# A change to a kernel

A Trainium2 kernel in raw Bass. Each change is traced through the code before it is run; then its result is given, and at the end why.

## The inputs

From the reference program:

~~~python
kernel_name = 'mk_perceiver_d1_seqx_r4_1b18ce'
~~~

The reference program's inputs, by name, type and shape:

~~~text
x: float32 [16, 64, 256]
ctx_1024: float32 [16, 1601, 256]
L0_xattn_Wq: float32 [256, 256]
L0_xattn_bq: float32 [256]
L0_xattn_Wk: float32 [256, 256]
L0_xattn_bk: float32 [256]
L0_xattn_Wv: float32 [256, 256]
L0_xattn_bv: float32 [256]
L0_xattn_Wo: float32 [256, 256]
L0_xattn_bo: float32 [256]
L0_attn_W_in: float32 [1160, 256]
L0_attn_W_conv: float32 [512, 1, 4]
L0_attn_b_conv: float32 [512]
L0_attn_A_log: float32 [8, 64, 64]
L0_attn_D: float32 [8, 64]
L0_attn_dt_bias: float32 [8]
L0_attn_norm_w: float32 [512]
L0_attn_W_out: float32 [256, 512]
L0_ffn_Ws1: float32 [256, 1024]
L0_ffn_bs1: float32 [1024]
L0_ffn_Ws2: float32 [512, 256]
L0_ffn_bs2: float32 [256]
L0_ffn_We1: float32 [12, 256, 1536]
L0_ffn_be1: float32 [12, 1536]
L0_ffn_We2: float32 [12, 768, 256]
L0_ffn_be2: float32 [12, 256]
L0_ffn_Wr: float32 [256, 12]
L0_ffn_br: float32 [12]
~~~

## The kernel

This version passes the check below. Parts that the changes do not touch are left out, as marked.

~~~python
from contextlib import ExitStack
import numpy as np
import concourse.bass as bass
from concourse import mybir
F32 = mybir.dt.float32
F32R = mybir.dt.float32r
BF16 = mybir.dt.bfloat16
U32 = mybir.dt.uint32
ALU = mybir.AluOpType
ACT = mybir.ActivationFunctionType
AX_X = mybir.AxisListType.X
P = 128
NB, L, D = 16, 64, 256
TOK = NB * L
TT = TOK // P
KD = D // P
LN_EPS = 1e-5
S = 1601
H, DH = 16, 16
ROWS = [P] * (S // P) + [S % P]
NT = len(ROWS)
HC = P // DH
HQ = 4
KW = 267
KCH = [(s0, min(KW, S - s0)) for s0 in range(0, S, KW)]
S_FIRST = len(KCH) // 2 * KW
# ... lines 27 to 29 left out
SUM_LAG = 2
LAG = 3
DI, NS, NH, HD = 512, 64, 8, 64
XC = DI // P
# ... lines 34 to 37 left out
E, HR, HS = 12, 768, 512
TAU = 1.5
RTILES = (2 * TOK + E * (P - 1)) // P
BUFS = 3
class Chain:
    def __init__(self, eng, sem):
        self.eng, self.sem, self.n = eng, sem, 0
    def did(self, ins):
        self.n += 1
        ins.then_inc(self.sem, 1)
        return self.n
    def wait(self):
        self.eng.wait_ge(self.sem, self.n)
# ... lines 51 to 57 stand in the diff
        chain = ctx.enter_context(nc.semaphore("l_chain"))
        block = ctx.enter_context(nc.Block())
# ... lines 60 to 65 stand in the diff
            c = Chain(pool, made)
            c.link(pool.memset(sb["ident"][:, :], 0.0))
            c.link(pool.memset(sb["hmask"][:, :], 1.0))
            c.link(pool.memset(sb["minus_half"][:, :], -0.5))
            c.link(pool.memset(sb["zeros"][:, :], 0.0))
            c.link(pool.affine_select(out=sb["ident"][:, :], in_=sb["ident"][:, :], compare_op=ALU.not_equal,
                                     fill=1.0, base=0, pattern=[[-1, P]], channel_multiplier=1))
            c.link(pool.affine_select(out=sb["hmask"][:, :], in_=sb["hmask"][:, :], compare_op=ALU.is_ge,
                                      fill=0.0, base=0, pattern=[[-DH, HC]], channel_multiplier=1))
            c.link(pool.affine_select(out=sb["hmask"][:, :], in_=sb["hmask"][:, :], compare_op=ALU.is_ge,
                                      fill=0.0, base=DH - 1, pattern=[[DH, HC]], channel_multiplier=-1))
        @block.vector
        def _(dve):
            dve.wait_ge(made, 7)
            for i in range(HQ):
                for c in range(KD):
                    ins = nc.vector.tensor_reduce(sb["qmask"][:, c * HQ + i:c * HQ + i + 1], sb["hmask"][:, i::HQ],
                                                  AX_X, ALU.add)
            ins.then_inc(chain, 1)
def layer_norm(nc, sb, tag, xln=None):
    with ExitStack() as ctx:
# ... lines 87 to 90 left out
        if xln is None:
            xln = ctx.enter_context(nc.sbuf_tensor(f"{tag}_xln", [P, TT, D], F32))
        ps = ctx.enter_context(nc.psum_tensor(f"{tag}_ps", [P, 4, 512], F32))
        chain = ctx.enter_context(nc.semaphore(f"{tag}_chain"))
        var_ready = ctx.enter_context(nc.semaphore(f"{tag}_var_ready"))
        rstd_ready = ctx.enter_context(nc.semaphore(f"{tag}_rstd_ready"))
        xln_ready = ctx.enter_context(nc.semaphore(f"{tag}_xln_ready"))
        turned = ctx.enter_context(nc.semaphore(f"{tag}_turned"))
        copied = ctx.enter_context(nc.semaphore(f"{tag}_copied"))
        block = ctx.enter_context(nc.Block())
        @block.vector
        def _(dve):
            c = Chain(dve, chain)
            for t in range(TT):
                c.did(nc.vector.bn_stats(stats[:, t, :], sb["x"][:, t, :]))
            c.wait()
            for t in range(TT):
                c.did(nc.vector.bn_aggr(mv[:, t, :], stats[:, t, :]))
            c.wait()
            nc.vector.tensor_scalar(vare[:, :], mv[:, :, 1], LN_EPS, None, ALU.add).then_inc(var_ready, 1)
            dve.wait_ge(rstd_ready, 1)
            for t in range(TT):
                nc.vector.tensor_scalar(xln[:, t, :], sb["x"][:, t, :], mv[:, t, 0:1], rstd[:, t:t + 1],
                                        ALU.subtract, ALU.mult).then_inc(xln_ready, 1)
        @block.gpsimd
        def _(pool):
            pool.wait_ge(var_ready, 1)
            pool.tensor_tensor(rstd[:, :], vare[:, :], sb["minus_half"][:, :], ALU.pow).then_inc(rstd_ready, 1)
        @block.tensor
        def _(pe):
            for t in range(TT):
                pe.wait_ge(xln_ready, t + 1)
                if t >= 4:
                    pe.wait_ge(copied, t - 3)
                for c in range(KD):
                    ins = nc.tensor.transpose(ps[:, t % 4, c * P:(c + 1) * P], xln[:, t, c * P:(c + 1) * P],
                                              sb["ident"][:, :])
                ins.then_inc(turned, 1)
        @block.scalar
        def _(act):
            for t in range(TT):
                act.wait_ge(turned, t + 1)
                nc.scalar.copy(sb["xlnT"][:, :, t * P:(t + 1) * P],
                               ps[:, t % 4, 0:KD * P].rearrange("p (c s) -> p c s", c=KD)).then_inc(copied, 1)
def load_ssm(sp, d, m, loaded):
    w = d["w_inT"].rearrange("(c p) n -> p c n", p=P)
    bcol, ccol = 2 * DI, 2 * DI + NS
    for dst, src in ((m["wx"][:, :, :], w[:, :, DI:2 * DI]), (m["wz"][:, :, :], w[:, :, 0:DI]),
                     (m["wb"][:, :, 0:NS], w[:, :, bcol:bcol + NS]), (m["wb"][:, :, NS:P], w[:, :, bcol:bcol + NS]),
                     (m["wc"][:, :, 0:NS], w[:, :, ccol:ccol + NS]), (m["wc"][:, :, NS:P], w[:, :, ccol:ccol + NS]),
                     (m["wdt"][:, :, :], w[:, :, ccol + NS:ccol + NS + NH]),
                     (m["convw"][:, :, :], d["w_conv"]), (m["convb"][:, :], d["b_conv"]),
                     (m["dtb"][:, :], d["dt_bias"].rearrange("(h a) -> h a", a=1)), (m["A"][:, :], d["a_log"]),
                     (m["dskip"][:, :], d["dskip"]), (m["nw"][:, :], d["norm_w"]),
# ... lines 145 to 150 stand in the diff
    c.link(pool.memset(m["seldt"][:, :, :], 0.0))
    c.link(pool.memset(m["fold"][:, :, :], 0.0))
    c.link(pool.memset(m["ones"][:, :], 1.0))
    for i in range(3):
        v = m["sel"][32 * i:32 * i + 32, :, :, :]
        c.link(pool.affine_select(out=v, in_=v, compare_op=ALU.not_equal, fill=1.0, base=0,
                                  pattern=[[-2, 16], [-1, 2], [0, NS]], channel_multiplier=1))
    flat = m["fold"][:, :, :].rearrange("p j k -> p (j k)")
    for e in range(2):
        c.link(pool.memset(flat[NS * e:NS * (e + 1), e::34], 1.0))
# ... lines 161 to 175 stand in the diff
        made = ctx.enter_context(nc.semaphore("q_made"))
        block = ctx.enter_context(nc.Block())
# ... lines 178 to 196 stand in the diff
            for m in range(KD):
                for n in range(2):
                    for k in range(KD):
                        ins = nc.tensor.matmul(ps[:, 2 * m + n, :], wq[:, k, m * P:(m + 1) * P],
                                               sb["xlnT"][:, k, n * 512:(n + 1) * 512],
                                               start=(k == 0), stop=(k == KD - 1))
                    ins.then_inc(done, 1)
        @block.scalar
        def _(act):
            act.wait_ge(loaded, 32)
            nc.scalar.mul(bqs[:, :], bq[:, :], DH ** -0.5).then_inc(scaled, 1)
            act.wait_ge(scaled, 1)
            for j in range(2 * KD):
                m, n = j // 2, j % 2
                act.wait_ge(done, j + 1)
                nc.scalar.activation(q[:, m, n * 512:(n + 1) * 512], ps[:, j, :], ACT.Identity,
                                     bias=bqs[:, m:m + 1], scale=DH ** -0.5).then_inc(scaled, 1)
                act.wait_ge(scaled, j + 2)
                nc.scalar.copy(a["qTh"][:, m, n * 512:(n + 1) * 512], q[:, m, n * 512:(n + 1) * 512])\
                    .then_inc(high, 1)
        @block.vector
        def _(dve):
            for j in range(2 * KD):
                m, n = j // 2, j % 2
                dve.wait_ge(high, j + 1)
                part = a["qTh"][:, m, n * 512:(n + 1) * 512].bitcast(F32)
                nc.vector.tensor_tensor(a["qTl"][:, m, n * 512:(n + 1) * 512], q[:, m, n * 512:(n + 1) * 512],
                                        part, ALU.subtract)
def attention(nc, d, sb, a):
    with ExitStack() as ctx:
        def sbuf(name, shape, dt=F32):
# ... lines 228 to 234 stand in the diff
        mx = sbuf("mx", [P, SLOTS, H])
        vb = sbuf("vb", [P, SLOTS, D])
        half = sbuf("half", [P, H, L // 2])
# ... lines 238 to 240 left out
        vn = sbuf("vn", [P, SLOTS, D])
        otmp = sbuf("otmp", [P, KD, HQ, L])
        ps_s = [ctx.enter_context(nc.psum_tensor(f"ps_s{i}", [P, 2, 512], F32)) for i in range(2)]
# ... lines 244 to 250 stand in the diff
        kT_ready = sem("kT_ready")
        v_product = sem("v_product")
        vb_ready = sem("vb_ready")
# ... lines 254 to 266 left out
        block = ctx.enter_context(nc.Block())
# ... lines 268 to 277 left out
        def is_first(n):
            return isinstance(n, int) and n == 0
        def is_last(n):
            return isinstance(n, int) and n == NB - 1
        def before(t, par, back):
            i = (NT * par + t - back) % (2 * NT)
            return ROWS[i % NT], SLOT[i], i % 2
# ... lines 285 to 295 stand in the diff
            def spread_part(n, par, j):
                c, part = j // 2, j % 2
                src = (a["qTh"], a["qTl"])[part]
                pool.tensor_tensor(
                    qbd[par][part][:, c, :, :],
                    src[:, c, bass.ds(n * L, L)].bitcast(F32).unsqueeze(1).broadcast_to([P, HC, L]),
                    sb["hmask"][:, :].unsqueeze(2).broadcast_to([P, HC, L]), ALU.mult).then_inc(qbd_ready, 1)
            def scale_values(g, par, t):
                rows, slot, i = before(t, par, SUM_LAG)
# ... lines 305 to 312 left out
            def batch(n, par):
# ... lines 314 to 316 left out
                for t in range(NT):
                    g = n * NT + t
                    rows, slot, i = before(t, par, 0)
# ... lines 320 to 324 left out
                    pool.tensor_tensor(half[0:rows, :, :], prob[0:rows, slot, :, 0:L // 2],
                                       prob[0:rows, slot, :, L // 2:L], ALU.add).then_inc(half_ready, 1)
# ... lines 327 to 329 left out
                    pool.tensor_tensor(quarter[0:rows, i, :, :], half[0:rows, :, 0:L // 4],
                                       half[0:rows, :, L // 4:L // 2], ALU.add).then_inc(quarter_ready, 1)
# ... lines 332 to 338 left out
        def _(act):
            def keys(n, par, j):
                m, (s0, w) = j % KD, KCH[j // KD]
                act.wait_ge(k_product, n * NK + j + 1)
                nc.scalar.activation(kT[par][0][:, m, s0:s0 + w], ps_k[j % 2][:, 0:w], ACT.Identity,
                                     bias=a["bk"][:, m:m + 1]).then_inc(kh_ready, 1)
            def batch(n, par):
# ... lines 346 to 348 left out
                for t in range(NT):
                    g = n * NT + t
                    rows, slot, _ = before(t, par, 0)
                    if t >= NT - NK and not is_last(n):
                        keys(n + 1, 1 - par, t - NT + NK)
# ... lines 354 to 359 stand in the diff
            def keys(n, par, j):
                m, (s0, w) = j % KD, KCH[j // KD]
                if j % (NK // 2) == 0:
                    pe.wait_ge(ctx_loaded[par][j // (NK // 2)], (n - par) * 8 + 16)
                if not (is_first(n) and j < 2):
                    pe.wait_ge(kT_ready, n * NK + j - 1)
                for k in range(KD):
                    ins = nc.tensor.matmul(ps_k[j % 2][:, 0:w], a["wk"][:, k, m * P:(m + 1) * P],
                                           ctxT[par][:, k, s0:s0 + w], start=(k == 0), stop=(k == KD - 1))
                ins.then_inc(k_product, 1)
            def values_product(g, n, par, t, back):
                rows, slot, i = before(t, par, back)
# ... lines 372 to 383 left out
            def batch(n, par):
# ... lines 385 to 387 left out
                for t in range(NT):
                    g = n * NT + t
                    rows, slot, i = before(t, par, 0)
                    s0 = t * P
# ... lines 392 to 396 left out
                    ins.then_inc(v_product, 1)
# ... lines 398 to 408 left out
                    if t >= NT - NK and not is_last(n):
                        keys(n + 1, 1 - par, t - NT + NK)
                    if not (isinstance(g, int) and g < LAG):
                        values_product(g - LAG, n - 1 if t < LAG else n, par, t, LAG)
# ... lines 413 to 418 stand in the diff
            def sum_tile(g, par, t):
                rows, slot, i = before(t, par, SUM_LAG)
                dve.wait_ge(quarter_ready, g + 1)
                if not (isinstance(g, int) and g < 2):
                    dve.wait_ge(rz_ready, g - 1)
                nc.vector.tensor_reduce(z[0:rows, i, :], quarter[0:rows, i, :, :], AX_X, ALU.add)\
                    .then_inc(z_ready, 1)
            def invert_tile(g, par, t):
                rows, slot, i = before(t, par, SUM_LAG)
# ... lines 428 to 430 left out
                nc.vector.reciprocal(rz[0:rows, i, :], z[0:rows, i, :]).then_inc(rz_ready, 1)
            def take_output(n):
                o = ps_o[:, :].rearrange("p (c i l) -> p (c i) l", c=KD, i=HQ)
                dve.wait_ge(pv_done, n * NT + NT)
                if not is_first(n):
                    dve.wait_ge(o_read, n)
                nc.vector.tensor_tensor(
                    otmp[:, :, :, :].rearrange("p c i l -> p (c i) l"), o,
                    sb["qmask"][:, :].unsqueeze(2).broadcast_to([P, KD * HQ, L]), ALU.mult).then_inc(o_masked, 1)
# ... lines 440 to 444 left out
            def low_keys(n, par, j):
                m, (s0, w) = j % KD, KCH[j // KD]
                dve.wait_ge(kh_ready, n * NK + j + 1)
                nc.vector.scalar_tensor_tensor(out=kT[par][1][:, m, s0:s0 + w], in0=ps_k[j % 2][:, 0:w],
                                               scalar=a["bk"][:, m:m + 1],
                                               in1=kT[par][0][:, m, s0:s0 + w].bitcast(F32),
                                               op0=ALU.add, op1=ALU.subtract).then_inc(kT_ready, 1)
            def batch(n, par):
# ... lines 453 to 455 left out
                for t in range(NT):
                    g = n * NT + t
                    rows, slot, i = before(t, par, 0)
                    early = isinstance(g, int) and g < 4
                    summed = not (isinstance(g, int) and g < SUM_LAG)
                    if summed:
                        sum_tile(g - SUM_LAG, par, t)
                    dve.wait_ge(v_product, g + 1)
                    if not early:
                        dve.wait_ge(vn_ready, g - 3)
                    nc.vector.tensor_tensor(vb[0:rows, slot, :], ps_v[0:rows, 0:D], a["bv"][0:rows, :], ALU.add)\
# ... lines 467 to 471 left out
                    nc.vector.tensor_reduce(mx[0:rows, slot, :], scores, AX_X, ALU.max).then_inc(max_ready, 1)
# ... lines 473 to 475 left out
                    nc.vector.tensor_tensor(prob[0:rows, slot, :, :], scores,
                                            mx[0:rows, slot, :].unsqueeze(2).broadcast_to([rows, H, L]),
                                            ALU.subtract).then_inc(sub_ready, 1)
# ... lines 479 to 484 left out
            def tail():
                for k in range(SUM_LAG):
                    g = NB * NT - SUM_LAG + k
                    sum_tile(g, 0, k)
# ... lines 489 to 494 stand in the diff
        ps = ctx.enter_context(nc.psum_tensor("op_ps", [P, TT, 512], F32))
        biased = ctx.enter_context(nc.semaphore("op_biased"))
        done = ctx.enter_context(nc.semaphore("op_done"))
        block = ctx.enter_context(nc.Block())
        @block.tensor
        def _(pe):
            for t in range(TT):
                for c in range(KD):
                    ins = nc.tensor.matmul(ps[:, t, 0:D], a["oT"][:, c, t * P:(t + 1) * P], a["wo"][:, c, :],
                                           start=(c == 0), stop=(c == KD - 1))
                ins.then_inc(done, 1)
        @block.vector
        def _(dve):
            for t in range(TT):
                nc.vector.tensor_tensor(sb["x"][:, t, :], sb["x"][:, t, :], a["bo"][:, :], ALU.add).then_inc(biased, 1)
            for t in range(TT):
# ... lines 511 to 517 stand in the diff
        def sem(name):
            return ctx.enter_context(nc.semaphore(name))
# ... lines 520 to 526 stand in the diff
        bc_ready = sem("sp_bc_ready")
        z_ready = sem("sp_z_ready")
# ... lines 529 to 534 left out
        dt_ready = sem("sp_dt_ready")
        hi_ready = sem("sp_hi_ready")
# ... lines 537 to 543 stand in the diff
            kind, c = jobs[j]
            if kind == "dt":
# ... lines 546 to 552 left out
        def banks(j, rows=P):
            return ps[j % 4][0:rows, :, :].rearrange("p a s -> p (a s)")
        def source(s):
# ... lines 556 to 565 stand in the diff
                    if s == 0:
                        sp.dma_start(m["dt3"][NH * i:NH * (i + 1), :], part[i][0:NH, 0, :]).then_inc(moved[0], 16)
                        continue
# ... lines 569 to 576 stand in the diff
            for j, (kind, c) in enumerate(jobs):
                if j >= 4:
                    out_of(pe, j - 4)
                w = {"x": m["wx"][:, :, c * P:(c + 1) * P], "z": m["wz"][:, :, c * P:(c + 1) * P],
                     "b": m["wb"][:, :, :], "c": m["wc"][:, :, :], "dt": m["wdt"][:, :, :]}[kind]
                rows = NH if kind == "dt" else P
                for n in range(2):
                    for k in range(KD):
                        ins = nc.tensor.matmul(ps[j % 4][0:rows, n, :], w[:, k, :],
                                               sb["xlnT"][:, k, n * 512:(n + 1) * 512],
                                               start=(k == 0), stop=(k == KD - 1))
                ins.then_inc(product, 1)
        @block.scalar
        def _(act):
            def conv_first(c):
                act.wait_ge(product, c + 2)
                if c >= 2:
                    act.wait_ge(x_ready, c - 1)
                nc.scalar.activation(conv[:, c % 2, :, :].rearrange("p b l -> p (b l)"), banks(c + 1), ACT.Identity,
                                     bias=m["convb"][:, c:c + 1], scale=m["convw"][:, c, 3:4]).then_inc(conv_bias, 1)
# ... lines 597 to 600 left out
            def high(s):
# ... lines 602 to 605 left out
                if s >= 2:
                    act.wait_ge(moved[s % 2], 16 * sum(moves(r) for r in range(s % 2, s, 2)))
                nc.scalar.copy(part[0][0:rows_of(s), s % 2, :], source(s)).then_inc(hi_ready, 1)
            def middle(s):
                act.wait_ge(left_ready, s + 1)
                nc.scalar.copy(part[1][0:rows_of(s), s % 2, :], left[0:rows_of(s), s % 2, :]).then_inc(mid_ready, 1)
            act.wait_ge(loaded, SSM_LOADS * 16)
            nc.scalar.activation(m["A"][:, :], m["A"][:, :], ACT.Exp).then_inc(a_exp, 1)
            act.wait_ge(product, 1)
# ... lines 615 to 641 left out
        def _(dve):
# ... lines 643 to 654 left out
            def leave(s):
# ... lines 656 to 658 left out
                nc.vector.tensor_tensor(left[0:rows_of(s), s % 2, :], source(s), part[0][0:rows_of(s), s % 2, :],
                                        ALU.subtract).then_inc(left_ready, 1)
            def low(s):
                dve.wait_ge(mid_ready, s + 1)
                nc.vector.tensor_tensor(part[2][0:rows_of(s), s % 2, :], left[0:rows_of(s), s % 2, :],
                                        part[1][0:rows_of(s), s % 2, :], ALU.subtract).then_inc(lo_ready, 1)
            def keep(name, j):
                dve.wait_ge(product, j + 1)
# ... lines 667 to 670 left out
            nc.vector.scalar_tensor_tensor(out=dt_a[:, :, :], in0=dt_v[:, :, :], scalar=0.0, in1=dt_a[:, :, :],
                                           op0=ALU.max, op1=ALU.add).then_inc(dt_ready, 1)
# ... lines 673 to 685 left out
            keep("BT", XC + 1)
            low(3)
# ... lines 688 to 694 stand in the diff
        def sem(name):
            return ctx.enter_context(nc.semaphore(name))
        DECAYS, INPS, STATES, SEEN = 2, 4, 4, 4
        decay = sbuf("decay", [P, DECAYS, TOK])
        inp = sbuf("inp", [P, INPS, TOK])
        state = sbuf("state", [P, STATES, TOK])
        seen = sbuf("seen", [P, SEEN, TOK])
# ... lines 702 to 710 left out
        folded = sem("m_folded")
        y_skip = sem("m_y_skip")
        y_out = sem("m_y_out")
        block = ctx.enter_context(nc.Block())
# ... lines 715 to 727 left out
        def _(pe):
            def fold(c, k, g):
                q, j = order[k]
                pe.wait_ge(seen_ready, g + 1)
                if k == 0 and not isinstance(c, int):
                    pe.wait_ge(y_skip, c)
                for n in range(2):
                    ins = nc.tensor.matmul(ps_y[32 * q:32 * q + 32, n, :], m["fold"][:, j, :],
                                           seen[:, k % SEEN, n * 512:(n + 1) * 512],
# ... lines 737 to 742 stand in the diff
                    if k % 32 == 0:
                        if has(c, k, 1):
# ... lines 745 to 763 left out
        def _(act):
            def chunk(c):
                for k in range(UNITS):
                    q, j = order[k]
                    g = c * UNITS + k
                    if k % 32 == 0:
                        act.wait_ge(dt_ready, c * 2 + k // 32 + 1)
                    if has(c, k, DECAYS):
                        act.wait_ge(state_ready, g - DECAYS + 1)
                    nc.scalar.activation(decay[:, k % DECAYS, :], flat(ps_dt), ACT.Exp,
                                         scale=m["A"][:, bass.ds(c * UNITS + 16 * q + j, 1)]).then_inc(decay_ready, 1)
            chunks(act, chunk)
        @block.vector
        def _(dve):
# ... lines 778 to 784 left out
            def take_output(c):
                dve.wait_ge(folded, c * UNITS + UNITS)
                x = m["xs"][:, bass.ds(c, 1), :].rearrange("p a s -> p (a s)")
                nc.vector.scalar_tensor_tensor(out=x, in0=x, scalar=m["dskip"][:, bass.ds(c, 1)], in1=flat(ps_y),
                                               op0=ALU.mult, op1=ALU.add).then_inc(y_skip, 1)
            def gate_output(c):
# ... lines 791 to 793 left out
                nc.vector.tensor_tensor(y, x, y, ALU.mult).then_inc(y_out, 1)
# ... lines 795 to 815 left out
        def _(pool):
            def chunk(c):
                for k in range(UNITS):
                    g = c * UNITS + k
                    pool.wait_ge(state_ready, g + 1)
                    if has(c, k, SEEN):
                        pool.wait_ge(folded, g - SEEN + 1)
# ... lines 823 to 893 stand in the diff
    sp.wait_ge(cleared, 1)
    for i in range(3):
        r = 32 * i
        sp.dma_start(f["bias"][r:r + E, 0:2 * HR], d["be1"]).then_inc(f["bias_loaded"], 16)
        sp.dma_start(f["bias"][r:r + E, 2 * HR:2 * HR + D], d["be2"]).then_inc(f["bias_loaded"], 16)
        sp.dma_start(f["bias"][r + E:r + E + 1, 0:2 * HS], d["bs1"]).then_inc(f["bias_loaded"], 16)
        sp.dma_start(f["bias"][r + E:r + E + 1, 2 * HR:2 * HR + D], d["bs2"]).then_inc(f["bias_loaded"], 16)
    sp.dma_start(f["ws1"][:, :, :], d["ws1"].rearrange("(c p) n -> p c n", p=P)).then_inc(f["ws_loaded"], 16)
    sp.dma_start(f["ws2"][:, :, :], d["ws2"].rearrange("(c p) n -> p c n", p=P)).then_inc(f["ws_loaded"], 16)
def clear_biases(pool, f, cleared):
    pool.memset(f["bias"][:, :], 0.0).then_inc(cleared, 1)
def build_routing(pool, f, made):
    def iota(out, pattern, mult=0):
# ... lines 907 to 913 left out
    c.link(pool.affine_select(out=f["before"][:, :], in_=f["before"][:, :], compare_op=ALU.is_ge, fill=0.0,
                              base=-1, pattern=[[1, P]], channel_multiplier=-1))
# ... lines 916 to 919 left out
    for i in range(3):
        rows = slice(32 * i, 32 * i + 32)
# ... lines 922 to 943 stand in the diff
            return ctx.enter_context(nc.sbuf_tensor(name, shape, dt))
        def sem(name):
            return ctx.enter_context(nc.semaphore(name))
# ... lines 947 to 957 left out
        tiles = sbuf("tiles", [P, E])
# ... lines 959 to 985 left out
        chain, logits_ready = sem("e_chain"), sem("e_logits_ready")
# ... lines 987 to 999 left out
        block = ctx.enter_context(nc.Block())
# ... lines 1001 to 1025 left out
        def _(sp):
# ... lines 1027 to 1044 left out
        def _(pool):
# ... lines 1046 to 1070 left out
        def _(pe):
            def up(kind, T, turn, b, half):
                w, q = width(kind), T * 2 + half
                if kind == "shared":
                    weights, rows = f["ws1"][:, :, :], sb["xlnT"][:, :, T * P:(T + 1) * P]
                    biases, n = f["sel_shared"][:, :], 2 * HS
                else:
                    weights, rows = w1[b][:, :].rearrange("p (c n) -> p c n", c=KD), xT[b][:, :, :]
                    biases, n = sel[:, bass.ds(T - TT, 1), :].rearrange("p a s -> p (a s)"), 2 * HR
# ... lines 1080 to 1087 left out
                    nc.tensor.matmul(ps[half][:, 0:w], biases, f["biases"][:, col:col + w], start=True, stop=False)
# ... lines 1089 to 1101 left out
            def down(kind, T, turn, b, half):
                q, chunks = T * 2 + half, width(kind) // P
                if kind == "shared":
                    weights, biases = f["ws2"][:, :, :], f["sel_shared"][:, :]
                else:
                    weights = w2[b][:, :].rearrange("p (c n) -> p c n", c=HR // P)
                    biases = sel[:, bass.ds(T - TT, 1), :].rearrange("p a s -> p (a s)")
# ... lines 1109 to 1113 left out
                    nc.tensor.matmul(ps_y[:, 0:D], biases, f["biases"][:, 2 * HR:2 * HR + D], start=True, stop=False)
# ... lines 1115 to 1144 left out
                nc.tensor.matmul(ps_r, f["before"][:, :], f["taken"][:, :, :].rearrange("p t e -> p (t e)"),
                                 start=True, stop=False,
                                 skip_group_check=True)
# ... lines 1148 to 1167 left out
        def _(act):
# ... lines 1169 to 1195 left out
        def _(dve):
# ... lines 1197 to 1261 left out
            def take_y(kind, T, turn, b):
# ... lines 1263 to 1266 left out
                else:
                    if not known(turn, 1):
                        dve.wait_ge(y_stored[b], turn * 16)
                    nc.vector.tensor_copy(y[b][:, :], ps_y[:, 0:D]).then_inc(y_taken, 1)
# ... lines 1271 to 1299 left out
def perceiver_layer(nc, d):
    with ExitStack() as ctx:
        def sbuf(name, shape, dt=F32, to=ctx):
            return to.enter_context(nc.sbuf_tensor(name, shape, dt))
        sb = {"x": sbuf("x_sb", [P, TT, D]), "xlnT": sbuf("xlnT", [P, KD, TOK]), "ident": sbuf("ident", [P, P]),
# ... lines 1305 to 1312 stand in the diff
            ("wr", [P, KD, E], F32), ("br", [P, E], F32), ("experts", [P, E], F32), ("row", [P, 1], F32),
            ("part_row", [96, 1], F32), ("tile_no", [P, RTILES], F32), ("full", [P, TT], F32), ("one", [P, E], F32),
            ("before", [P, P], BF16), ("all", [P, P], BF16), ("taken", [P, TT + 1, E], BF16),
            ("sel_shared", [96, P], BF16), ("biases", [96, 2 * HR + D], BF16))})
        with ExitStack() as ssm:
            ssm_loaded = ssm.enter_context(nc.semaphore("ssm_loaded"))
            m = {n: sbuf(n, s, dt, to=ssm) for n, s, dt in (
                ("wx", [P, KD, DI], F32), ("wz", [P, KD, DI], F32), ("wb", [P, KD, P], F32), ("wc", [P, KD, P], F32),
                ("wdt", [P, KD, NH], F32), ("convw", [P, XC, 4], F32), ("convb", [P, XC], F32), ("dtb", [NH, 1], F32),
                ("A", [P, XC * UNITS], F32), ("sel", [96, 16, 2, NS], BF16), ("seldt", [3 * NH, NH, P], BF16),
# ... lines 1323 to 1332 stand in the diff
            f.update({n: sbuf(n, s, dt, to=ssm) for n, s, dt in (
                ("xln", [P, TT, D], F32), ("ws1", [P, KD, 2 * HS], F32), ("ws2", [P, HS // P, D], F32))})
            with ExitStack() as part:
# ... lines 1336 to 1344 stand in the diff
    import numpy as _np
    import concourse.bacc as _bacc
# ... lines 1347 to 1381 left out
~~~

## The check

Each version is built for the chip and then run in the instruction-level simulator with its race detector on. The run must end, and the outputs must be finite and agree with the reference within bounds. A version can fail by a data race, a semaphore race, a deadlock, NaN or inf, wrong values, a read of memory that it has not written, or a refusal by the build. The simulator fills memory that was never written with NaN and refuses most reads of bytes that still belong to an earlier tile.

## Change 1, to the kernel above

~~~diff
--- before.py
+++ after.py
@@ -51,7 +51,11 @@
     def link(self, ins):
         self.did(ins)
         self.wait()
-def load_inputs(nc, d, sb):
+def load_context(sp, d, a, n, par, h):
+    s0, s1 = ((0, S_FIRST), (S_FIRST, S))[h]
+    sp.dma_start(a["ctxT"][par][:, :, s0:s1], d["ctxT"][n].rearrange("(c p) s -> p c s", p=P)[:, :, s0:s1])\
+      .then_inc(a["ctx_loaded"][par][h], 16)
+def load_inputs(nc, d, sb, a, m, ssm_loaded, slots_cleared):
     with ExitStack() as ctx:
         loaded = ctx.enter_context(nc.semaphore("l_loaded"))
         made = ctx.enter_context(nc.semaphore("l_made"))
@@ -60,6 +64,22 @@
         @block.sync
         def _(sp):
             sp.dma_start(sb["x"][:, :, :], d["x"].rearrange("(t p) d -> p t d", p=P)).then_inc(loaded, 16)
+            sp.dma_start(a["wq"][:, :, :], d["wq"].rearrange("(c p) n -> p c n", p=P)).then_inc(a["q_loaded"], 16)
+            sp.dma_start(a["bq"][:, :], d["bq"]).then_inc(a["q_loaded"], 16)
+            sp.dma_start(a["wk"][:, :, :], d["wk"].rearrange("(c p) n -> p c n", p=P)).then_inc(a["loaded"], 16)
+            load_context(sp, d, a, 0, 0, 0)
+            for name in ("wv", "wo"):
+                sp.dma_start(a[name][:, :, :], d[name].rearrange("(c p) n -> p c n", p=P)).then_inc(a["loaded"], 16)
+            sp.dma_start(a["bk"][:, :], d["bk"]).then_inc(a["loaded"], 16)
+            sp.dma_start(a["bv"][:, :], d["bv"].partition_broadcast(P)).then_inc(a["loaded"], 16)
+            sp.dma_start(a["bo"][:, :], d["bo"].partition_broadcast(P)).then_inc(a["loaded"], 16)
+            load_context(sp, d, a, 0, 0, 1)
+            for h in range(2):
+                load_context(sp, d, a, 1, 1, h)
+            load_ssm(sp, d, m, ssm_loaded)
+            sp.wait_ge(made, 4)
+            sp.dma_start(d["x_slots"].rearrange("(t p) d -> p t d", p=P),
+                         sb["zeros"][:, :].unsqueeze(1).broadcast_to([P, RTILES, D])).then_inc(slots_cleared, 16)
             sp.wait_ge(loaded, 16)
         @block.gpsimd
         def _(pool):
@@ -145,6 +165,7 @@
                      (m["w_out"][:, :, :], d["w_outT"].rearrange("(c p) n -> p c n", p=P))):
         sp.dma_start(dst, src).then_inc(loaded, 16)
 SSM_LOADS = 14
+A_LOADS = 6
 def build_selectors(pool, m, made):
     c = Chain(pool, made)
     c.link(pool.memset(m["sel"][:, :, :, :], 0.0))
@@ -161,15 +182,12 @@
     for i in range(3):
         c.link(pool.affine_select(out=m["seldt"][:, :, :], in_=m["seldt"][:, :, :], compare_op=ALU.not_equal,
                                   fill=1.0, base=-NH * i, pattern=[[-1, NH], [0, P]], channel_multiplier=1))
-def query_projection(nc, d, sb, a, m, ssm_loaded, slots_cleared):
+def query_projection(nc, sb, a, m):
     with ExitStack() as ctx:
-        wq = ctx.enter_context(nc.sbuf_tensor("wq", [P, KD, D], F32))
-        bq = ctx.enter_context(nc.sbuf_tensor("bq", [P, KD], F32))
+        wq, bq, loaded = a["wq"], a["bq"], a["q_loaded"]
         q = ctx.enter_context(nc.sbuf_tensor("q", [P, KD, TOK], F32))
         bqs = ctx.enter_context(nc.sbuf_tensor("bqs", [P, KD], F32))
         ps = ctx.enter_context(nc.psum_tensor("q_ps", [P, 4, 512], F32))
-        loaded = ctx.enter_context(nc.semaphore("q_loaded"))
-        rest = ctx.enter_context(nc.semaphore("q_rest"))
         scaled = ctx.enter_context(nc.semaphore("q_scaled"))
         done = ctx.enter_context(nc.semaphore("q_done"))
         high = ctx.enter_context(nc.semaphore("q_high"))
@@ -178,19 +196,6 @@
         @block.gpsimd
         def _(pool):
             build_selectors(pool, m, made)
-        @block.sync
-        def _(sp):
-            sp.dma_start(wq[:, :, :], d["wq"].rearrange("(c p) n -> p c n", p=P)).then_inc(loaded, 16)
-            sp.dma_start(bq[:, :], d["bq"]).then_inc(loaded, 16)
-            for name, t in (("wk", a["wk"]), ("wv", a["wv"]), ("wo", a["wo"])):
-                sp.dma_start(t[:, :, :], d[name].rearrange("(c p) n -> p c n", p=P)).then_inc(rest, 16)
-            sp.dma_start(a["bk"][:, :], d["bk"]).then_inc(rest, 16)
-            sp.dma_start(a["bv"][:, :], d["bv"].partition_broadcast(P)).then_inc(rest, 16)
-            sp.dma_start(a["bo"][:, :], d["bo"].partition_broadcast(P)).then_inc(rest, 16)
-            load_ssm(sp, d, m, ssm_loaded)
-            sp.dma_start(d["x_slots"].rearrange("(t p) d -> p t d", p=P),
-                         sb["zeros"][:, :].unsqueeze(1).broadcast_to([P, RTILES, D])).then_inc(slots_cleared, 16)
-            sp.wait_ge(rest, 96)
         @block.tensor
         def _(pe):
             pe.wait_ge(loaded, 32)
@@ -228,7 +233,7 @@
             return ctx.enter_context(nc.sbuf_tensor(name, shape, dt))
         def sem(name):
             return ctx.enter_context(nc.semaphore(name))
-        ctxT = [sbuf(f"ctxT{b}", [P, KD, S]) for b in range(2)]
+        ctxT, ctx_loaded = a["ctxT"], a["ctx_loaded"]
         kT = [[sbuf(f"kT{b}{part}", [P, KD, S], F32R) for part in "hl"] for b in range(2)]
         qbd = [[sbuf(f"qbd{b}{part}", [P, KD, HC, L], F32R) for part in "hl"] for b in range(2)]
         prob = sbuf("prob", [P, SLOTS, H, L])
@@ -244,7 +249,6 @@
         ps_v = ctx.enter_context(nc.psum_tensor("ps_v", [P, 512], F32))
         ps_k = [ctx.enter_context(nc.psum_tensor(f"ps_k{i}", [P, 512], F32)) for i in range(2)]
         ps_o = ctx.enter_context(nc.psum_tensor("ps_o", [P, 512], F32))
-        ctx_loaded = [[sem(f"ctx_loaded{b}_{h}") for h in range(2)] for b in range(2)]
         qbd_ready = sem("qbd_ready")
         k_product = sem("k_product")
         kh_ready = sem("kh_ready")
@@ -285,11 +289,11 @@
         @block.sync
         def _(sp):
             def batch(n, par):
-                for h, (s0, s1, tiles) in enumerate(((0, S_FIRST, -(-S_FIRST // P)), (S_FIRST, S, NT))):
-                    if not (isinstance(n, int) and n < 2):
-                        sp.wait_ge(v_product, (n - 2) * NT + tiles)
-                    sp.dma_start(ctxT[par][:, :, s0:s1], d["ctxT"][n].rearrange("(c p) s -> p c s", p=P)[:, :, s0:s1])\
-                      .then_inc(ctx_loaded[par][h], 16)
+                if isinstance(n, int) and n < 2:
+                    return
+                for h, tiles in enumerate((-(-S_FIRST // P), NT)):
+                    sp.wait_ge(v_product, (n - 2) * NT + tiles)
+                    load_context(sp, d, a, n, par, h)
             pairs(sp, batch)
         @block.gpsimd
         def _(pool):
@@ -354,6 +358,7 @@
                     act.wait_ge(sub_ready, g + 1)
                     nc.scalar.activation(prob[0:rows, slot, :, :], prob[0:rows, slot, :, :], ACT.Exp)\
                         .then_inc(exp_ready, 1)
+            act.wait_ge(a["loaded"], 16 * A_LOADS)
             pairs(act, batch)
         @block.tensor
         def _(pe):
@@ -413,6 +418,7 @@
             def tail():
                 for k in range(LAG):
                     values_product(NB * NT - LAG + k, NB - 1, 0, k, LAG)
+            pe.wait_ge(a["loaded"], 16 * A_LOADS)
             pairs(pe, batch, tail)
         @block.vector
         def _(dve):
@@ -489,6 +495,7 @@
                     invert_tile(g, 0, k)
                 take_output(NB - 1)
                 fold_output(NB - 1)
+            dve.wait_ge(a["loaded"], 16 * A_LOADS)
             pairs(dve, batch, tail)
 def output_projection(nc, sb, a):
     with ExitStack() as ctx:
@@ -511,7 +518,9 @@
                 dve.wait_ge(done, t + 1)
                 dve.wait_ge(biased, t + 1)
                 nc.vector.tensor_tensor(sb["x"][:, t, :], sb["x"][:, t, :], ps[:, t, 0:D], ALU.add)
-def ssm_projections(nc, sb, m, loaded):
+def moves(s):
+    return 3 if s == 0 else 12
+def ssm_projections(nc, d, sb, m, f, loaded, moved):
     with ExitStack() as ctx:
         def sbuf(name, shape, dt=F32):
             return ctx.enter_context(nc.sbuf_tensor(name, shape, dt))
@@ -520,7 +529,7 @@
         conv = sbuf("conv", [P, 2, NB, L])
         dt_v = sbuf("dt_v", [NH, NB, L])
         dt_a = sbuf("dt_a", [NH, NB, L])
-        part = [sbuf(f"part{i}", [P, 2, TOK], BF16) for i in range(3)]
+        part = m["part"]
         left = sbuf("left", [P, 2, TOK])
         ps = [ctx.enter_context(nc.psum_tensor(f"sp_ps{i}", [P, 2, 512], F32)) for i in range(4)]
         product = sem("sp_product")
@@ -537,7 +546,9 @@
         left_ready = sem("sp_left_ready")
         mid_ready = sem("sp_mid_ready")
         lo_ready = sem("sp_lo_ready")
-        moved = [sem("sp_moved0"), sem("sp_moved1")]
+        cleared, made, left_bias = sem("sp_cleared"), sem("sp_made"), sem("sp_left_bias")
+        f["bias"] = sbuf("bias", [96, 2 * HR + D])
+        f["rounded"] = sbuf("rounded", [96, 2 * HR + D], BF16)
         block = ctx.enter_context(nc.Block())
         jobs = [("dt", 0)] + [("x", c) for c in range(XC)] + [("b", 0), ("c", 0)] + [("z", c) for c in range(XC)]
         def out_of(eng, j):
@@ -556,10 +567,14 @@
             return dt_a[:, :, :].rearrange("p b l -> p (b l)") if s == 0 else m["xs"][:, s - 1, :]
         def rows_of(s):
             return NH if s == 0 else P
-        def moves(s):
-            return 3 if s == 0 else 12
+        @block.gpsimd
+        def _(pool):
+            clear_biases(pool, f, cleared)
+            build_routing(pool, f, made)
+            bias_parts(pool, f, left_bias)
         @block.sync
         def _(sp):
+            load_experts(sp, d, f, cleared)
             for s in range(XC + 1):
                 sp.wait_ge(lo_ready, s + 1)
                 for i in range(3):
@@ -569,8 +584,6 @@
                     for q in range(4):
                         sp.dma_start(m["xs3"][32 * i:32 * i + 32, 4 * (s - 1) + q, :],
                                      part[i][32 * q:32 * q + 32, s % 2, :]).then_inc(moved[s % 2], 16)
-            for i in range(2):
-                sp.wait_ge(moved[i], 16 * sum(moves(s) for s in range(i, XC + 1, 2)))
         @block.tensor
         def _(pe):
             pe.wait_ge(loaded, SSM_LOADS * 16)
@@ -688,7 +701,7 @@
             keep("CT", XC + 2)
             leave(4)
             low(4)
-def state_space(nc, sb, m):
+def state_space(nc, sb, m, moved):
     with ExitStack() as ctx:
         def sbuf(name, shape, dt=F32):
             return ctx.enter_context(nc.sbuf_tensor(name, shape, dt))
@@ -737,6 +750,9 @@
                                            start=(j == 0), stop=(j == 15), skip_group_check=True)
                 ins.then_inc(folded, 1)
             def chunk(c):
+                splits = (0, 1) if isinstance(c, int) else range(XC + 1)
+                for i in range(2):
+                    pe.wait_ge(moved[i], 16 * sum(moves(s) for s in splits if s % 2 == i))
                 for k in range(UNITS):
                     q, j = order[k]
                     g = c * UNITS + k
@@ -823,71 +839,61 @@
                     pool.tensor_tensor(seen[:, k % SEEN, :], state[:, k % STATES, :], m["CT"][:, :], ALU.mult)\
                         .then_inc(seen_ready, 1)
             chunks(pool, chunk)
-def ssm_output(nc, d, sb, m, f):
+def ssm_output(nc, sb, m):
     with ExitStack() as ctx:
         ms = ctx.enter_context(nc.sbuf_tensor("so_ms", [P, TT], F32))
         rr = ctx.enter_context(nc.sbuf_tensor("so_rr", [P, TT], F32))
         ps_m = ctx.enter_context(nc.psum_tensor("so_ps_m", [P, 512], F32))
-        ps = ctx.enter_context(nc.psum_tensor("so_ps", [P, 4, 512], F32))
+        ps = ctx.enter_context(nc.psum_tensor("so_ps", [P, TT, D], F32))
         squared = ctx.enter_context(nc.semaphore("so_squared"))
         scaled = ctx.enter_context(nc.semaphore("so_scaled"))
+        folded = ctx.enter_context(nc.semaphore("so_folded"))
         summed = ctx.enter_context(nc.semaphore("so_summed"))
         mean_ready = ctx.enter_context(nc.semaphore("so_mean_ready"))
         rr_ready = ctx.enter_context(nc.semaphore("so_rr_ready"))
         product = ctx.enter_context(nc.semaphore("so_product"))
-        added = ctx.enter_context(nc.semaphore("so_added"))
-        f["bias"] = ctx.enter_context(nc.sbuf_tensor("bias", [96, 2 * HR + D], F32))
-        f["rounded"] = ctx.enter_context(nc.sbuf_tensor("rounded", [96, 2 * HR + D], BF16))
-        cleared = ctx.enter_context(nc.semaphore("so_cleared"))
-        made = ctx.enter_context(nc.semaphore("so_made"))
-        left_ready = ctx.enter_context(nc.semaphore("so_left_ready"))
-        part_ready = ctx.enter_context(nc.semaphore("so_part_ready"))
         block = ctx.enter_context(nc.Block())
-        @block.sync
-        def _(sp):
-            load_experts(sp, d, f, cleared)
         @block.scalar
         def _(act):
             for c in range(XC):
                 nc.scalar.activation(m["xs"][:, c, :], m["yg"][:, c, :], ACT.Square).then_inc(squared, 1)
-            bias_parts_high(act, nc, f, left_ready, part_ready)
         @block.tensor
         def _(pe):
-            pe.wait_ge(squared, XC)
+            pe.wait_ge(scaled, XC)
             for t in range(TT):
                 for c in range(XC):
-                    ins = nc.tensor.matmul(ps_m[:, t:t + 1], m["xs"][:, c, t * P:(t + 1) * P], m["ones"][:, :],
-                                           start=(c == 0), stop=(c == XC - 1))
-            ins.then_inc(summed, 1)
-            pe.wait_ge(scaled, XC)
-            for t in range(TT):
-                if t >= 4:
-                    pe.wait_ge(added, t - 3)
-                for c in range(XC):
-                    ins = nc.tensor.matmul(ps[:, t % 4, 0:D], m["yg"][:, c, t * P:(t + 1) * P], m["w_out"][:, c, :],
+                    ins = nc.tensor.matmul(ps[:, t, :], m["yg"][:, c, t * P:(t + 1) * P], m["w_out"][:, c, :],
                                            start=(c == 0), stop=(c == XC - 1))
                 ins.then_inc(product, 1)
+                if t == TT // 2:
+                    pe.wait_ge(folded, XC - 1)
+                    for u in range(TT):
+                        ins = nc.tensor.matmul(ps_m[:, u:u + 1], m["xs"][:, 0, u * P:(u + 1) * P], m["ones"][:, :],
+                                               start=True, stop=True)
+                    ins.then_inc(summed, 1)
         @block.vector
         def _(dve):
             for c in range(XC):
                 nc.vector.tensor_scalar(m["w_out"][:, c, :], m["w_out"][:, c, :], m["nw"][:, c:c + 1], None, ALU.mult)\
                     .then_inc(scaled, 1)
+            for c in range(1, XC):
+                dve.wait_ge(squared, c + 1)
+                if c > 1:
+                    dve.wait_ge(folded, c - 1)
+                nc.vector.tensor_tensor(m["xs"][:, 0, :], m["xs"][:, 0, :], m["xs"][:, c, :], ALU.add)\
+                    .then_inc(folded, 1)
             dve.wait_ge(summed, 1)
             nc.vector.tensor_scalar(ms[:, :], ps_m[:, 0:TT], 1.0 / DI, RMS_EPS, ALU.mult, ALU.add)\
                 .then_inc(mean_ready, 1)
             dve.wait_ge(rr_ready, 1)
             for t in range(TT):
-                dve.wait_ge(product, t + 1)
-                nc.vector.scalar_tensor_tensor(out=sb["x"][:, t, :], in0=ps[:, t % 4, 0:D], scalar=rr[:, t:t + 1],
-                                               in1=sb["x"][:, t, :], op0=ALU.mult, op1=ALU.add).then_inc(added, 1)
+                dve.wait_ge(product, t // 2 * 2 + 2)
+                nc.vector.scalar_tensor_tensor(out=sb["x"][:, t, :], in0=ps[:, t, :], scalar=rr[:, t:t + 1],
+                                               in1=sb["x"][:, t, :], op0=ALU.mult, op1=ALU.add)
         @block.gpsimd
         def _(pool):
-            clear_biases(pool, f, cleared)
-            build_routing(pool, f, made)
             pool.wait_ge(mean_ready, 1)
             pool.tensor_tensor(rr[:, :], ms[:, :], sb["minus_half"][:, :], ALU.pow).then_inc(rr_ready, 1)
-            pool.wait_ge(rr_ready, 1)
-            bias_parts_left(pool, f, left_ready, part_ready)
 def load_experts(sp, d, f, cleared):
     sp.dma_start(f["wr"][:, :, :], d["wr"].rearrange("(c p) n -> p c n", p=P)).then_inc(f["wr_loaded"], 16)
     sp.dma_start(f["br"][:, :], d["br"].partition_broadcast(P)).then_inc(f["wr_loaded"], 16)
@@ -922,22 +928,15 @@
         c.link(iota(f["part_row"][rows, :], [[0, 1]], 1))
         c.link(pool.affine_select(out=f["sel_shared"][rows, :], in_=f["sel_shared"][rows, :], compare_op=ALU.not_equal,
                                   fill=1.0, base=-E, pattern=[[0, P]], channel_multiplier=1))
-def bias_parts_high(act, nc, f, left_ready, part_ready):
-    act.wait_ge(f["bias_loaded"], 16 * 12)
-    nc.scalar.copy(f["rounded"][:, :], f["bias"][:, :]).then_inc(part_ready, 1)
-    nc.scalar.copy(f["biases"][0:32, :], f["bias"][0:32, :])
-    act.wait_ge(left_ready, 2)
-    nc.scalar.copy(f["rounded"][:, :], f["bias"][:, :]).then_inc(part_ready, 1)
-    nc.scalar.copy(f["biases"][32:64, :], f["bias"][32:64, :])
-    act.wait_ge(left_ready, 3)
-    nc.scalar.copy(f["biases"][64:96, :], f["bias"][64:96, :])
-def bias_parts_left(pool, f, left_ready, part_ready):
-    c = Chain(pool, left_ready)
-    for i in range(2):
-        pool.wait_ge(part_ready, i + 1)
-        for r in range(32 * (i + 1), 96, 32):
-            c.link(pool.tensor_tensor(f["bias"][r:r + 32, :], f["bias"][r:r + 32, :], f["rounded"][r:r + 32, :],
-                                      ALU.subtract))
+def bias_parts(pool, f, chain):
+    c = Chain(pool, chain)
+    pool.wait_ge(f["bias_loaded"], 16 * 12)
+    for i in range(3):
+        rows = [slice(r, r + 32) for r in range(32 * i, 96, 32)]
+        c.link(pool.tensor_copy(f["biases"][rows[0], :], f["bias"][rows[0], :]))
+        for r in rows[1:]:
+            c.link(pool.tensor_copy(f["rounded"][r, :], f["bias"][r, :]))
+            c.link(pool.tensor_tensor(f["bias"][r, :], f["bias"][r, :], f["rounded"][r, :], ALU.subtract))
 def experts(nc, d, sb, f):
     with ExitStack() as ctx:
         def sbuf(name, shape, dt=F32):
@@ -1305,8 +1304,6 @@
               "hmask": sbuf("hmask", [P, HC]), "qmask": sbuf("qmask", [P, KD * HQ]),
               "minus_half": sbuf("minus_half", [P, TT]), "zeros": sbuf("zeros", [P, D])}
         slots_cleared = ctx.enter_context(nc.semaphore("slots_cleared"))
-        load_inputs(nc, d, sb)
-        layer_norm(nc, sb, "ln1")
         f = {n: ctx.enter_context(nc.semaphore(n)) for n in ("wr_loaded", "bias_loaded", "ws_loaded")}
         f["slots_cleared"] = slots_cleared
         f.update({n: sbuf(n, s, dt) for n, s, dt in (
@@ -1323,10 +1320,18 @@
                 ("fold", [P, 16, 32], F32), ("ones", [P, 1], F32), ("dskip", [P, XC], F32), ("nw", [P, XC], F32),
                 ("w_out", [P, XC, D], F32))}
             with ExitStack() as part:
-                a = {n: sbuf(n, s, F32R if n[:2] == "qT" else F32, to=part) for n, s in (
+                a = {n: part.enter_context(nc.semaphore(f"a_{n}")) for n in ("q_loaded", "loaded")}
+                a["ctx_loaded"] = [[part.enter_context(nc.semaphore(f"ctx_loaded{b}_{h}")) for h in range(2)]
+                                   for b in range(2)]
+                a["ctxT"] = [sbuf(f"ctxT{b}", [P, KD, S], to=part) for b in range(2)]
+                a.update({n: sbuf(n, s, F32R if n[:2] == "qT" else F32, to=part) for n, s in (
                     ("qTh", [P, KD, TOK]), ("qTl", [P, KD, TOK]), ("oT", [P, KD, TOK]), ("wk", [P, KD, D]),
-                    ("wv", [P, KD, D]), ("wo", [P, KD, D]), ("bk", [P, KD]), ("bv", [P, D]), ("bo", [P, D]))}
-                query_projection(nc, d, sb, a, m, ssm_loaded, slots_cleared)
+                    ("wv", [P, KD, D]), ("wo", [P, KD, D]), ("bk", [P, KD]), ("bv", [P, D]), ("bo", [P, D]))})
+                with ExitStack() as early:
+                    a.update({"wq": sbuf("wq", [P, KD, D], to=early), "bq": sbuf("bq", [P, KD], to=early)})
+                    load_inputs(nc, d, sb, a, m, ssm_loaded, slots_cleared)
+                    layer_norm(nc, sb, "ln1")
+                    query_projection(nc, sb, a, m)
                 attention(nc, d, sb, a)
                 output_projection(nc, sb, a)
             layer_norm(nc, sb, "ln2")
@@ -1336,9 +1341,11 @@
                 m.update({n: sbuf(n, s, dt, to=part) for n, s, dt in (
                     ("xs", [P, XC, TOK], F32), ("yg", [P, XC, TOK], F32), ("BT", [P, TOK], F32), ("CT", [P, TOK], F32),
                     ("xs3", [96, 4 * XC, TOK], BF16), ("dt3", [3 * NH, TOK], BF16))})
-                ssm_projections(nc, sb, m, ssm_loaded)
-                state_space(nc, sb, m)
-                ssm_output(nc, d, sb, m, f)
+                m["part"] = [sbuf(f"part{i}", [P, 2, TOK], BF16, to=part) for i in range(3)]
+                moved = [part.enter_context(nc.semaphore(f"moved{i}")) for i in range(2)]
+                ssm_projections(nc, d, sb, m, f, ssm_loaded, moved)
+                state_space(nc, sb, m, moved)
+                ssm_output(nc, sb, m)
             layer_norm(nc, sb, "ln3", f["xln"])
             experts(nc, d, sb, f)
 def kernel(**inputs):
~~~

### Trace

1. The hunks in order.
- `load_context` is new. `load_inputs` now issues wq, bq (`q_loaded`), wk, wv, wo, bk, bv, bo (`a["loaded"]`), ctxT for batches 0 and 1, `load_ssm` and the `x_slots` clear.
- `A_LOADS = 6`.
- `query_projection` loses its sync block and `wait_ge(rest, 96)`.
- `attention` takes ctxT and `ctx_loaded` from `a`; SP skips n < 2; ACT, PE and DVE wait on `a["loaded"]`.
- `ssm_projections`: `part` and `moved` come from outside; `bias`, `rounded` and the bias and routing work move here; the closing waits on `moved` go.
- `state_space`: PE waits on `moved` per chunk.
- `ssm_output`: `so_ps` becomes [P, TT, D]; squares are folded on DVE; `added` goes.
- `bias_parts` moves wholly to GpSimd.
- `perceiver_layer`: new allocation order and scopes.

2. Does the `x_slots` clear read `zeros` too early? The `zeros` memset is the fourth link of the chain on `made`, and `sp.wait_ge(made, 4)` precedes the DMA. Each link waits for itself before the next issues, so the value 4 can only mean that memset. Closed.

3. Load counts. `q_loaded` receives two DMAs, 32, and PE and ACT wait for 32. `a["loaded"]` receives wk, wv, wo, bk, bv, bo, six DMAs, 96 = `16 * A_LOADS`. Both waits are for the full total; by the Trainium skill (DMA: Bandwidth & Descriptors), a lower count can pass before the first DMA has fully landed when DMAs in flight share a semaphore. The removed `wait_ge(rest, 96)` covered wk, wv, wo (PE), bk (ACT, DVE), bv, bo (DVE); all three engines now wait themselves, and `output_projection` reads wo and bo on the same two engines later. `loaded` for x still gets 16 alone. wq and bq are freed with `early` only after their readers waited for 32.

4. `ctx_loaded[par][h]`: PE waits `(n - par) * 8 + 16`. n=0: 16, n=1: 16, both from `load_inputs`; n=2: 32, from the SP load gated by `v_product >= tiles`; n=15: 14·8+16 = 128, eight loads of parity 1. S_FIRST = 3·267 = 801, tiles = 7 and NT = 13, as before. The refill gate is unchanged and implies PE passed the wait for 16, so no two loads on one semaphore overlap.

5. SBUF during attention: ctxT (2·2·1601·4 = 25616 bytes) was already live there; it only moves outward. wq and bq are released before attention. In the early phase ctxT is an addition, but kT, qbd and prob are absent. In the SSM phase `bias` (1792·4 = 7168) and `rounded` (3584) join `ssm_projections`, and `part` (3·4096 = 12288) stays through `state_space`. The visible tensors there: sb about 18 KiB, m weights about 30, f about 30, xs/yg/BT/CT/xs3/dt3 74, part 12, four state buffers 56, roughly 220 if counted loosely, so a byte sum is due.

6. Byte sum for `state_space`. sb: 8192+8192+512+32+32+32+1024 = 18016. f first group: biases 3584, before/all/sel_shared 768, wr 96, taken 216, tile_no (RTILES = 3572//128 = 27) 108, small ones about 190: 4962. m: wx 4096, wz 4096, wb 1024, wc 1024, wdt 64, convw 64, sel 4096, seldt 2048, fold 2048, w_out 4096, A and small ones about 1100 with UNITS at 64: about 23760. xln 8192, ws1 8192, ws2 4096 = 20480. xs 16384, yg 16384, BT 4096, CT 4096, xs3 32768, dt3 2048 = 75776. part 12288. decay 8192 plus 3·16384 = 57344. Total about 212,600. The limit from the Trainium skill (SBUF — State Buffer) is about 208 KiB, about 212,800. A is 4·64·4 = 1024, convb, dtb, ones, dskip, nw 56, so m is 23736; the f small ones are 48+48+4+4+32+48 = 184, so f is 4956. Exact total: 18016+4956+23736+20480+75776+12288+57344 = 212,596, leaving about 200 bytes. Lines 702 to 710 are left out, and alignment padding is not printed; UNITS = 64 is inferred from `c * 2 + k // 32`. On the printed lines it fits, narrowly.

7. The `moved` waits. Split s moves 3 DMAs (s=0) or 12; parity 0 holds s=0,2,4 (27 DMAs, 432), parity 1 holds s=1,3 (24, 384). For an integer c, `splits = (0, 1)`: waits 48 on `moved[0]` and 192 on `moved[1]`. Chunk 0 needs dt3 (s=0) and xs3 columns 0 to 3 (s=1), which is what those values cover. Can later increments meet these waits early? `high(2)` waits `moved[0] >= 48` before writing part, and SP issues the s=2 DMAs only after `lo_ready >= 3`, so the first 48 belong to s=0 alone; likewise `high(3)` waits 192 on `moved[1]`. The values are ones already waited on, with every later increment ordered behind. For a non-integer c the waits are the totals 432 and 384. `chunks` is in the left-out lines; the printed `fold` line `if k == 0 and not isinstance(c, int): wait_ge(y_skip, c)` guards `ps_y` for every chunk after the first only if chunk 0 alone is an integer, which agrees with this reading. `part` now outlives the block, so s=3 and s=4 transfers in flight read live bytes. Any non-PE reader of xs3 or dt3 would be in omitted lines; the 96 and 24 partition layouts match the selectors `sel` and `seldt` as matmul operands.

8. GpSimd bias work. SP starts with `load_experts`: wr, br, `wait_ge(cleared, 1)`, twelve bias DMAs (192), ws1, ws2. The pool clears first, so no cycle arises. `bias_parts` waits 192, then i=0: biases[0:32], round and subtract rows 32 and 64; i=1: biases[32:64], round and subtract row 64; i=2: biases[64:96]. This is the same high, middle, low split as before. Each step is linked, all operands are SBUF with equal 32-aligned start partitions, and all bias DMAs land before `bias` is freed. `wr_loaded`, `ws_loaded` and their tensors live outside the block.

9. `ssm_output` PSUM. `so_ps` is 8·256·4 = 8192 bytes, four banks, plus one for `ps_m`. Tiles t and t+1 (t even) share a bank. `start=True` for tile 1 clears bits over the bank after tile 0's group is complete; the Trainium skill (PSUM — Partial Sum Buffer) states that data is kept. DVE waits `t // 2 * 2 + 2`: t=0,1 need 2, t=4 needs 6, t=7 needs 8, so both writers of a bank finish before it is read. No slot is reused, so `added` is unneeded. `ps_m` is a [P, 512] tensor allocated first, a whole bank, read after `summed`.

10. The fold. c=1 waits `squared >= 2` for xs[0] and xs[1]; c=2 waits 3 and `folded >= 1`; c=3 waits 4 and `folded >= 2`. PE at t=4 waits `folded >= 3`, then writes eight single-column sums. DVE reaches the fold without needing PE; `summed`, `mean_ready`, `rr_ready` follow in a line. The value is the same sum over 512 channels. The pool's dropped `wait_ge(rr_ready, 1)` served only the moved code.

11. No printed line gives a fault. The riskiest accesses are chunk 0 reading xs3 and dt3 while later transfers fly, closed by the `high(s)` wait on `moved`, and the shared banks, closed by `t // 2 * 2 + 2`. The main residual risk is a space refusal in `state_space`, with about 200 bytes spare on the printed tensors. The forecast is a pass.

Verdict before the run: it passes the check (chance of passing: 62 in 100).

### Result

The version passed the check.

## Why change 1 passed

A near version failed with a data race:

~~~text
PsumBankConflict: PSUM bank conflict (core 0): DVE READ(so_ps) and the earlier PE WRITE(so_ps) both use PSUM bank 3, partitions 0-31, and nothing orders them: the earlier instruction is PE instruction #4052 and engine DVE is only synchronized with PE instructions through #4048.
Prior Instruction I-8492 :  PE Matmult out=[dt.float32@so_ps_set+1280:[[2048, 128], [1, 256]]] in=[dt.float32@w_out_set+768:[[1024, 128], [1, 256]], dt.float32@yg_set+3712:[[4096, 128], [1, 128]]] start_tensor_calc=False stop_tensor_calc=True tile_size=(128, 128) tile_position=(0, 0)  update:S[so_product]++1
[cut]
~~~

From that version to this one:

~~~diff
--- before.py
+++ after.py
@@ -888,5 +888,5 @@
             dve.wait_ge(rr_ready, 1)
             for t in range(TT):
-                dve.wait_ge(product, t + 1)
+                dve.wait_ge(product, t // 2 * 2 + 2)
                 nc.vector.scalar_tensor_tensor(out=sb["x"][:, t, :], in0=ps[:, t, :], scalar=rr[:, t:t + 1],
                                                in1=sb["x"][:, t, :], op0=ALU.mult, op1=ALU.add)
~~~

The change packs eight result tiles into `so_ps`, shape `[P, TT, D]` in fp32. Each tile takes 256·4 = 1024 bytes per partition, so tiles t and t+1 (t even) share one 2 KiB bank. The deciding rule comes from the PSUM page named in step 9: a TensorE write and a VectorE read in one bank × quadrant collide even at different columns, so the guard goes by bank, not by address.

`dve.wait_ge(product, t // 2 * 2 + 2)` keeps that rule. It asks for 2, 2, 4, 4, 6, 6, 8, 8, so both groups of a bank are complete before either tile is read, and PE never returns to that bank.

The near version waits `t + 1`, which covers the tile's own bytes only. The message names I-8492, the write at `so_ps_set+1280` = 5·256, tile 5, with `w_out_set+768` (c = 3) and `yg_set+3712` = 3·1024 + 5·128. The DVE read is tile 4, since the read of tile 5 waits for 6 and so covers that write. Tile 4 waits for 5 only. The furthest PE point known to DVE is its earlier wait on `summed`, the last of the eight `ps_m` matmuls issued after tile 4. That fits #4048, four matmuls (the group of tile 5) short of #4052. The same wait covers tiles 0 to 4, which is why the first two banks show no conflict. Tiles 4 and 5 in bank 3 fits `ps_m` taking bank 0. The old kernel also waited `t + 1`; there `[P, 4, 512]` gave each slot `t % 4` its own bank, and PE waited on `added` before it reused a slot. On a chip the page predicts `PSUM_COLLISION` if the two accesses overlap in time (not run).

The trace in hindsight. Step 9 decided it, pairing tiles by bank and closing on `t // 2 * 2 + 2`. Step 8 stands: `bias_parts` waits for all twelve bias DMAs (192) inside the block that owns `bias`. Step 6's total recounts to 212,596, but it rested on inferred `UNITS` = 64, on left-out lines and on unknown padding; the pass settles that the build found space. Step 7 rested on the left-out `chunks` and on unseen readers of `xs3` and `dt3`; the race detector found nothing there. Step 4 rested on left-out PE lines for `v_product`. Step 5's loose figures overstate m (about 23 KiB, not 30) and f (about 25, not 30), so its 220 is too high; step 6 corrects the sum.

To carry over. When a change packs several matmul results into a PSUM tensor with rows shorter than 2 KiB, work out which tiles share a bank and check that the reader's wait covers the last TensorE write into that bank that does not itself wait for the read, not just its own tile.
